# A change to a kernel

A Trainium2 kernel in raw Bass. Each change is traced through the code before it is run; then its result is given, and at the end why.

## The inputs

From the reference program:

~~~python
kernel_name = 'mk_seq_postln_d1_jaxref_r4_62a1d0'
~~~

The reference program's inputs, by name, type and shape:

~~~text
L0_attn_x: float32 [8, 512, 512]
L0_attn_in_proj_w: float32 [1536, 512]
L0_attn_in_proj_b: float32 [1536]
L0_attn_short_w: float32 [1536, 1, 3]
L0_attn_short_b: float32 [1536]
L0_attn_mlp_w0: float32 [64, 3]
L0_attn_mlp_b0: float32 [64]
L0_attn_sin_freq: float32 [1, 64]
L0_attn_mlp_w1: float32 [64, 64]
L0_attn_mlp_b1: float32 [64]
L0_attn_mlp_w2: float32 [64, 64]
L0_attn_mlp_b2: float32 [64]
L0_attn_mlp_w3: float32 [512, 64]
L0_attn_filter_bias: float32 [512]
L0_attn_out_proj_w: float32 [512, 512]
L0_attn_out_proj_b: float32 [512]
L0_ffn_wq_gate: int32 [1408, 512]
L0_ffn_s_gate: float32 [1408]
L0_ffn_wq_up: int32 [1408, 512]
L0_ffn_s_up: float32 [1408]
L0_ffn_wq_down: int32 [512, 1408]
L0_ffn_s_down: float32 [512]
~~~

## The kernel

This version passes the check below. Parts that the changes do not touch are left out, as marked.

~~~python
from contextlib import ExitStack
import concourse.bass as bass
from concourse import mybir
P = 128
NSEQ, L, D = 8, 512, 512
HID = 1408
TB = L // P
CB = D // P
HB = HID // P
TAPS = 3
ORDER = 64
EPS = 1e-5
ZERO_POINT = 128.0
V, X1, X0 = 0, 1, 2
COLS = {V: 2, X1: 1, X0: 0}
MAGIC = 12582912.0
TWO_PI = 6.283185307179586
TWO_PI_HI = 6.28125
PI_BELOW = 3.1415925
F32 = mybir.dt.float32
F32R = mybir.dt.float32r
F16 = mybir.dt.float16
BF16 = mybir.dt.bfloat16
I32 = mybir.dt.int32
ALU = mybir.AluOpType
ACT = mybir.ActivationFunctionType
def plan(i, attn, prev, ffn, tail):
    steps = []
    if attn or prev:
        steps += [("ip", 0, V)] * attn + [("conv", 0, V)] * attn
        steps += [("ip", 0, X1)] * attn
    if tail:
        steps += [("dn", -2, HB - 1)]
    steps += [("conv", 0, X1), ("v1", 0)] * attn
    if prev:
        steps += [("tp", -1, 0), ("ptsplit", -1, 0)]
    steps += [("ip", 0, X0), ("conv", 0, X0)] * attn
    if tail:
        steps += [("ln2", -2, 0), ("ln2", -2, 1), ("norm2", -2, 0), ("norm2", -2, 1)]
    if prev:
        steps += [("iv", -1, 0), ("tp", -1, 1), ("ptsplit", -1, 1), ("iv", -1, 1), ("z", -1)]
    steps += [("tv", 0), ("vsplit", 0), ("fw", 0), ("prod", 0, 0), ("prod", 0, 1)] * attn
    if prev:
        steps += [("op", -1, 0)]
    steps += [("prod", 0, 2)] * attn
    if prev:
        steps += [("resid", -1)] + [("op", -1, tb) for tb in range(1, TB)]
        steps += [("ln1", -1, 0), ("ln1", -1, 1), ("norm1", -1, 0), ("norm1", -1, 1)]
    if ffn and not attn:
        steps += [("x2t", -1, 0), ("x2split", -1, 0), ("x2t", -1, 1), ("x2split", -1, 1)]
        steps += [("x2t", -1, 2), ("x2split", -1, 2), ("x2t", -1, 3), ("x2split", -1, 3)]
        steps += [("gu", -1, 0), ("h", -1, 0)]
        for j in range(1, HB):
            steps += [("gu", -1, j), ("dn", -1, j - 1), ("h", -1, j)]
    if not attn:
        return steps
    share = {1: [0, 1], 2: [2, 3, 4, 5], 3: [6, 7, 8, 9, 10]}
    for c in range(1, CB):
        js = list(share[c]) if ffn else []
        pending = [js[0] - 1] if ffn and js[0] > 0 else []
        def gu():
            if js:
                j = js.pop(0)
                pending.append(j)
                return [("gu", -1, j)], [("h", -1, j)]
            return [], []
        def dn():
            return [("dn", -1, pending.pop(0))] if pending else []
        steps += [("ip", c, V), ("conv", c, V), ("ip", c, X1)]
        steps += dn()
        steps += [("conv", c, X1), ("v1", c)]
        if c > 1:
            g, h = gu()
            steps += g
        else:
            g, h = [], []
        steps += [("tp", c - 1, 0), ("ptsplit", c - 1, 0), ("ip", c, X0)] + h + [("conv", c, X0)]
        steps += [("iv", c - 1, 0)]
        if c == 3:
            steps += dn()
            g, h = gu()
            steps += g + h
        steps += [("tp", c - 1, 1), ("ptsplit", c - 1, 1)]
        if c > 1:
            steps += dn()
            g, h = gu()
            steps += g
        else:
            g, h = [], []
        steps += [("iv", c - 1, 1), ("z", c - 1)] + h
        if c == 1 and ffn:
            for tb in range(TB):
                steps += [("x2t", -1, tb), ("x2split", -1, tb)]
        if c == 3 and i != NSEQ - 1:
            for tb in range(TB):
                steps += [("xt", 0, tb), ("xsplit", 0, tb)]
        steps += [("tv", c), ("vsplit", c)]
        if c > 1:
            steps += dn()
        g, h = gu()
        steps += g + h + [("fw", c), ("prod", c, 0)]
        steps += dn()
        g, h = gu()
        steps += g + [("prod", c, 1)] + h + [("prod", c, 2)]
    return steps
PRODUCTS = [
# ... lines 107 to 110 left out
FIRST_TO_TARGET = {(2, 2, 0), (0, 2, 0)}
STEPS_BEFORE = [[0, 2], [6, 8], [12, 16]]
PROD_STEPS = 20
BANK_B_READ, BANK_A_READ = 4, 18
def build(nc, x, win, wout, wg, wu, wd, fwd, shifted, inv, decay, z_pos, w0, w1, w2, w3, net_cols, fbias,
          conv_w, conv_cols, gate_cols, up_cols, down_row, out_row, identity, out):
    ctx = ExitStack()
    with ctx:
        def sb(name, shape, dt):
            return ctx.enter_context(nc.sbuf_tensor(name, shape, dt))
        def sem(name):
            return ctx.enter_context(nc.semaphore(name))
        win_hi, win_lo = (sb(f"win_{n}", [P, CB, 3 * D], F32R) for n in ("hi", "lo"))
        wout_hi, wout_lo = (sb(f"wout_{n}", [P, CB, D], F32R) for n in ("hi", "lo"))
        wg_sb, wu_sb = (sb(f"w{n}_sb", [P, CB, HID], BF16) for n in "gu")
# ... lines 126 to 128 left out
        filt = sb("filt", [P, CB, TB, 2, P], F32)
        ident = sb("ident", [P, P], F32)
        down_scale = sb("down_scale", [P, D], F32)
        out_bias = sb("out_bias", [P, D], F32)
        taps = sb("taps", [P, 12, TAPS], F32)
# ... lines 134 to 139 left out
        x_tile = sb("x_tile", [P, 2, D], F32)
        xT_hi, xT_lo = (sb(f"xT_{n}", [P, CB, L], F32R) for n in ("hi", "lo"))
        cv = [sb("conv_v", [P, L], F32), sb("conv_x1", [P, L], F32)]
        cx0 = [sb(f"conv_x0_{n}", [P, L], F32) for n in range(2)]
        vT_hi, vT_lo = (sb(f"vT_{n}", [P, TB, P], F32R) for n in ("hi", "lo"))
        by_re = sb("by_re", [P, 2 * TB, P], F32)
        by_im = sb("by_im", [P, 2 * TB, P], F32)
        tmp = [sb(f"tmp_{n}", [P, 4, P], F32) for n in range(2)]
        pT_hi, pT_lo = (sb(f"pT_{n}", [P, 4, P], F32R) for n in ("hi", "lo"))
        z_hi, z_lo = (sb(f"z_{n}", [P, CB, L], F32R) for n in ("hi", "lo"))
        x2 = sb("x2", [P, TB, D], F32)
        x2T_hi, x2T_lo = (sb(f"x2T_{n}", [P, CB, L], F16) for n in ("hi", "lo"))
        hid = sb("hid", [P, L], F32)
        hid_hi, hid_lo = (sb(f"hid_{n}", [P, L], F32R) for n in ("hi", "lo"))
# ... lines 154 to 158 left out
        down = [ctx.enter_context(nc.psum_tensor(f"down{n}", [P, D], F32)) for n in range(TB)]
        gate_ps = ctx.enter_context(nc.psum_tensor("gate_ps", [P, L], F32))
        up_ps = ctx.enter_context(nc.psum_tensor("up_ps", [P, L], F32))
        bank = [ctx.enter_context(nc.psum_tensor(f"attn{n}", [P, 512], F32)) for n in range(2)]
        proj_bank = {V: bank[0], X1: bank[1], X0: bank[1]}
# ... lines 164 to 168 left out
        res_in = [sem(f"res_in{n}") for n in range(TB)]
        stored = [sem(f"stored{n}") for n in range(TB)]
        stage_hi, stage_used, int_used = sem("stage_hi"), sem("stage_used"), sem("int_used")
# ... lines 172 to 174 left out
        xt_ready, ip_ready, tv_ready, fw_ready = sem("xt_ready"), sem("ip_ready"), sem("tv_ready"), sem("fw_ready")
        tp_ready, iv_ready, op_ready = sem("tp_ready"), sem("iv_ready"), sem("op_ready")
        xt_hi_done, xt_lo_done = sem("xt_hi_done"), sem("xt_lo_done")
        tap2_done, tap1_done, conv_done, v1_done = sem("tap2_done"), sem("tap1_done"), sem("conv_done"), sem("v1_done")
        vt_hi_done, vt_lo_done = sem("vt_hi_done"), sem("vt_lo_done")
        prod_step = sem("prod_step")
# ... lines 181 to 183 left out
        res_biased, ln2_scaled = sem("res_biased"), sem("ln2_scaled")
        ln_sum, ln_stats, ln_part, ln_var, ln_rstd, ln_shift, ln_done = (
            [sem(f"ln{w}_{n}") for w in (1, 2)] for n in ("sum", "stats", "part", "var", "rstd", "shift", "done"))
        x2t_ready, x2t_hi_done, x2t_lo_done = sem("x2t_ready"), sem("x2t_hi_done"), sem("x2t_lo_done")
        gate_ready, up_ready, dn_done = sem("gate_ready"), sem("up_ready"), sem("dn_done")
        silu_done, h_done, h_hi_done, h_lo_done = sem("silu_done"), sem("h_done"), sem("h_hi_done"), sem("h_lo_done")
        def f32(ap):
            return ap.bitcast(F32)
# ... lines 192 to 198 left out
        for kb in range(CB):
            floats.append((wout[kb * P:(kb + 1) * P, :], D, wout_hi[:, kb, :], wout_lo[:, kb, :]))
        codes = []
        for src, dst in ((wg, wg_sb), (wu, wu_sb)):
# ... lines 203 to 208 left out
        NFLOAT, NCODE = len(floats), len(codes)
        def bodies(eng, run):
            run(0, plan(0, 1, 0, 0, 0))
            run(1, plan(1, 1, 1, 1, 0))
            with eng.Fori(2, NSEQ - 1) as i:
                run(i, plan(2, 1, 1, 1, 1))
            run(NSEQ - 1, plan(NSEQ - 1, 1, 1, 1, 1))
            run(NSEQ, plan(NSEQ, 0, 1, 1, 1))
            run(NSEQ + 1, plan(NSEQ + 1, 0, 0, 0, 1))
        block = ctx.enter_context(nc.Block())
        @block.sync
        def _(sp):
            def load_x(s, tb):
                n = s * TB + tb
                return sp.dma_start(x_tile[:, tb % 2, :], x[bass.ds(n * P, P), :] if not isinstance(n, int)
                                    else x[n * P:(n + 1) * P, :]).then_inc(x_in[tb % 2], 16)
# ... lines 225 to 238 left out
            for m, (src, cols, _) in enumerate(codes):
                n = NFLOAT + m
                if n - TB < NFLOAT:
                    sp.wait_ge(stage_used, n - TB + 1)
                else:
                    sp.wait_ge(int_used, n - TB - NFLOAT + 1)
                sp.dma_start(x2[:, n % TB, :cols].bitcast(I32), src).then_inc(staged[n % TB], 16)
            def run(i, steps):
                has = {(s[0], s[1]) for s in steps}
                residuals(i, has)
                if ("xt", 0) in has:
                    for tb in range(TB):
                        sp.wait_ge(xt_ready, TB * i + TB + tb - 1)
                        load_x(i + 1, tb)
            def residuals(i, has):
                for tb in range(TB):
                    if ("ln2", -2) in has:
                        s = i - 2
                        sp.wait_ge(ln_done[1], TB * s + tb + 1)
                        row = (s * TB + tb) * P
                        dst = out[row:row + P, :] if isinstance(row, int) else out[bass.ds(row, P), :]
                        sp.dma_start(dst, x2[:, tb, :]).then_inc(stored[tb], 16)
                for tb in range(TB):
                    if ("ln1", -1) in has:
                        s = i - 1
                        if ("ln2", -2) in has:
                            sp.wait_ge(stored[tb], 16 * (s - 1) + 16)
                        else:
                            sp.wait_ge(int_used, NCODE)
                        row = (s * TB + tb) * P
                        src = x[row:row + P, :] if isinstance(row, int) else x[bass.ds(row, P), :]
                        sp.dma_start(x2[:, tb, :], src).then_inc(res_in[tb], 16)
            bodies(sp, run)
            for tb in range(TB):
                sp.wait_ge(stored[tb], 16 * NSEQ)
        @block.scalar
        def _(act):
            A = nc.scalar.activation
# ... lines 277 to 291 left out
            def split_stage(n):
                src, cols, hi, _ = floats[n]
                act.wait_ge(staged[n % TB], 16 * (n // TB) + 16)
                A(hi, x2[:, n % TB, :cols], ACT.Copy).then_inc(stage_hi, 1)
            def xsplit(s, tb):
                act.wait_ge(xt_ready, TB * s + tb + 1)
                src = bank[tb % 2][:, :].rearrange("p (c t) -> p c t", c=CB)
                A(xT_hi[:, :, tb * P:(tb + 1) * P], src, ACT.Copy).then_inc(xt_hi_done, 1)
# ... lines 300 to 318 left out
            def conv(n, c, t):
# ... lines 320 to 329 left out
                for a, b in ((0, 1), (1, 2), (2, L)):
                    last = A(dst[:, a:b], proj_bank[t][:, a:b], ACT.Identity, scale=taps[:, q, 2:3],
                             bias=conv_bias[:, min(a, 2), q:q + 1])
                last.then_inc(tap2_done, 1)
            def run(i, steps):
                for kind, *at in steps:
                    if kind in ("conv", "vsplit", "ptsplit", "z"):
                        c = at[0]
                        n = CB * i + c
                    if kind == "conv":
                        conv(n, c, at[1])
                    elif kind == "vsplit":
                        act.wait_ge(tv_ready, n + 1)
                        if not isinstance(n, int) or n > 0:
                            act.wait_ge(fw_ready, 2 * n)
                        A(vT_hi[:, :, :].rearrange("p a b -> p (a b)"), bank[0][:, :], ACT.Copy).then_inc(vt_hi_done, 1)
                    elif kind == "ptsplit":
                        h = at[1]
                        act.wait_ge(tp_ready, 2 * n + h + 1)
                        if not isinstance(n, int) or 2 * n + h > 0:
                            act.wait_ge(iv_ready, 2 * n + h)
                        A(pT_hi[:, :, :].rearrange("p a b -> p (a b)"), bank[0][:, :], ACT.Copy).then_inc(pt_hi_done, 1)
                    elif kind == "z":
                        cc = c % CB
                        act.wait_ge(z_done, n + 1)
                        if not isinstance(n, int) or n >= CB:
                            act.wait_ge(op_ready, n - cc)
                        A(z_hi[:, cc, :], cx0[cc % 2][:, :], ACT.Copy).then_inc(z_hi_done, 1)
                    elif kind == "xsplit":
                        tb = at[1]
                        act.wait_ge(ip_ready, 3 * CB * (i + 1))
                        xsplit(i + 1, tb)
                    elif kind in ("norm1", "norm2"):
                        s, half, w = i + at[0], at[1], 0 if kind == "norm1" else 1
                        act.wait_ge(ln_shift[w], 2 * s + half + 1)
                        for tb in (2 * half, 2 * half + 1):
                            A(x2[:, tb, :], x2[:, tb, :], ACT.Identity, scale=rstd[:, w, tb:tb + 1],
                              bias=shift[:, w, tb:tb + 1]).then_inc(ln_done[w], 1)
                    elif kind == "x2split":
                        s, tb = i + at[0], at[1]
                        act.wait_ge(x2t_ready, TB * s + tb + 1)
                        src = x2t_bank[tb][:, :].rearrange("p (c t) -> p c t", c=CB)
                        A(x2T_hi[:, :, tb * P:(tb + 1) * P], src, ACT.Copy).then_inc(x2t_hi_done, 1)
                    elif kind == "h":
                        s, j = i + at[0], at[1]
                        m = HB * s + j
                        act.wait_ge(gate_ready, m + 1)
                        if not isinstance(m, int) or m > 0:
                            act.wait_ge(h_lo_done, m)
                        A(hid[:, :], gate_ps[:, :], ACT.Silu, scale=gate_scale[:, j:j + 1]).then_inc(silu_done, 1)
                        act.wait_ge(h_done, m + 1)
                        if not isinstance(m, int) or m > 0:
                            act.wait_ge(dn_done, m)
                        A(hid_hi[:, :], hid[:, :], ACT.Copy).then_inc(h_hi_done, 1)
            bodies(act, run)
        @block.gpsimd
        def _(pool):
            G = nc.gpsimd
            G.memset(minus_half[:, :], -0.5).then_inc(half_set, 1)
            def convert(m0, count):
                for m in range(m0, min(m0 + count, NCODE)):
                    n, (_, cols, dst) = NFLOAT + m, codes[m]
                    pool.wait_ge(staged[n % TB], 16 * (n // TB) + 16)
                    G.tensor_scalar(dst, x2[:, n % TB, :cols].bitcast(I32), -ZERO_POINT, 1.0, ALU.add, ALU.mult)\
                     .then_inc(int_used, 1)
                return count
            def run(i, steps):
                converted = 0
                for kind, *at in steps:
                    if kind not in ("v1", "resid", "z", "ln1", "ln2") and (kind, at[-1]) != ("prod", 2):
                        continue
                    if kind in ("v1", "prod", "z"):
                        c = at[0]
                        n = CB * i + c
                    if kind == "v1":
                        pool.wait_ge(conv_done, 3 * n + 2)
                        G.tensor_tensor(cv[V][:, :], cv[V][:, :], cv[X1][:, :], ALU.mult).then_inc(v1_done, 1)
                    elif kind == "prod":
                        pool.wait_ge(prod_step, PROD_STEPS * (n + 1))
                        re, im = by_re[:, :, :].rearrange("p (i r) f -> p i r f", r=2), \
                            by_im[:, :, :].rearrange("p (i r) f -> p i r f", r=2)
                        G.tensor_tensor(re[:, :, 0, :], re[:, :, 0, :], im[:, :, 1, :], ALU.subtract)
                        G.tensor_tensor(re[:, :, 1, :], re[:, :, 1, :], im[:, :, 0, :], ALU.add).then_inc(spec_done, 1)
                    elif kind == "z":
                        cc = c % CB
                        pool.wait_ge(z_hi_done, n + 1)
                        G.tensor_tensor(z_lo[:, cc, :], cx0[cc % 2][:, :], f32(z_hi[:, cc, :]), ALU.subtract)\
                         .then_inc(z_lo_done, 1)
                    elif kind == "resid":
                        s = i + at[0]
                        for tb in range(TB):
                            pool.wait_ge(res_in[tb], 16 * s + 16)
                            if isinstance(s, int) and s == 0:
                                pool.wait_ge(late_in, 32)
                            G.tensor_tensor(x2[:, tb, :], x2[:, tb, :], out_bias[:, :], ALU.add).then_inc(res_biased, 1)
                    elif kind in ("ln1", "ln2"):
                        s, half, w = i + at[0], at[1], 0 if kind == "ln1" else 1
                        pool.wait_ge(ln_var[w], 2 * s + half + 1)
                        hs = slice(2 * half, 2 * half + 2)
                        G.tensor_tensor(rstd[:, w, hs], var_eps[:, w, hs], minus_half[:, :], ALU.pow)\
                         .then_inc(ln_rstd[w], 1)
                    if isinstance(i, int) and i == 0:
                        converted += convert(converted, 4)
            bodies(pool, run)
        @block.vector
        def _(dve):
            Vv = nc.vector
            TT, STT, TS = Vv.tensor_tensor, Vv.scalar_tensor_tensor, Vv.tensor_scalar
            def split_stage(n):
                _, cols, hi, lo = floats[n]
                dve.wait_ge(stage_hi, n + 1)
                TT(lo, x2[:, n % TB, :cols], f32(hi), ALU.subtract).then_inc(stage_used, 1)
            def xsplit(s, tb):
                dve.wait_ge(xt_hi_done, TB * s + tb + 1)
                src = bank[tb % 2][:, :].rearrange("p (c t) -> p c t", c=CB)
                ts = slice(tb * P, (tb + 1) * P)
                TT(xT_lo[:, :, ts], src, f32(xT_hi[:, :, ts]), ALU.subtract).then_inc(xt_lo_done, 1)
# ... lines 447 to 491 left out
            def products(n, c, part, seq, has_tail):
# ... lines 493 to 499 left out
                if part == 0 and c == 0 and has_tail:
                    dve.wait_ge(ln_sum[1], TB * (seq - 1))
                for k, (j, blocks, d) in enumerate(PRODUCTS[part]):
                    u = bank[1 - j // 2][:, :2 * P * blocks].rearrange("p (a f) -> p a f", f=P)
                    rows = slice(2 * (j + d), 2 * (j + d) + 2 * blocks)
                    base = PROD_STEPS * n + STEPS_BEFORE[part][k]
                    for r, (acc, t) in enumerate(((by_re, tmp[0]), (by_im, tmp[1]))):
                        re_or_im = filt[:, c, d, r:r + 1, :].to_broadcast([P, 2 * blocks, P])
                        if (j, blocks, d) in FIRST_TO_TARGET:
                            TT(acc[:, rows, :], u, re_or_im, ALU.mult).then_inc(prod_step, 1)
                        else:
                            dve.wait_ge(prod_step, base + r - 1)
                            TT(t[:, :2 * blocks, :], u, re_or_im, ALU.mult).then_inc(prod_step, 1)
                    if (j, blocks, d) not in FIRST_TO_TARGET:
                        for r, (acc, t) in enumerate(((by_re, tmp[0]), (by_im, tmp[1]))):
                            dve.wait_ge(prod_step, base + r + 1)
                            TT(acc[:, rows, :], acc[:, rows, :], t[:, :2 * blocks, :], ALU.add).then_inc(prod_step, 1)
            def run(i, steps):
                for kind, *at in steps:
# ... lines 519 to 521 left out
                    if kind == "conv":
                        t = at[1]
                        q = COLS[t] * CB + c
                        dst, src = cv[t] if t != X0 else cx0[c % 2], proj_bank[t]
                        dve.wait_ge(tap2_done, 3 * n + t + 1)
                        STT(out=dst[:, 1:], in0=src[:, :L - 1], scalar=taps[:, q, 1:2], in1=dst[:, 1:],
                            op0=ALU.mult, op1=ALU.add).then_inc(tap1_done, 1)
                        dve.wait_ge(tap1_done, 3 * n + t + 1)
                        STT(out=dst[:, 2:], in0=src[:, :L - 2], scalar=taps[:, q, 0:1], in1=dst[:, 2:],
                            op0=ALU.mult, op1=ALU.add).then_inc(conv_done, 1)
                    elif kind == "vsplit":
                        dve.wait_ge(vt_hi_done, n + 1)
# ... lines 534 to 542 left out
                    elif kind == "z":
                        dve.wait_ge(iv_ready, 2 * n + 2)
                        dve.wait_ge(conv_done, 3 * n + 3)
                        y = cx0[c % 2]
                        TT(y[:, :], bank[1][:, :], y[:, :], ALU.mult).then_inc(z_done, 1)
                    elif kind == "xsplit":
                        xsplit(i + 1, at[1])
                    elif kind == "ln1":
                        s, half = i + at[0], at[1]
                        for tb in (2 * half, 2 * half + 1):
                            dve.wait_ge(op_ready, TB * s + tb + 1)
                            dve.wait_ge(res_biased, TB * s + tb + 1)
                            TT(x2[:, tb, :], down[tb][:, :], x2[:, tb, :], ALU.add).then_inc(ln_sum[0], 1)
                        moments(0, s, half)
                    elif kind == "ln2":
                        s, half = i + at[0], at[1]
                        if half == 0:
                            dve.wait_ge(dn_done, HB * (s + 1))
                            if isinstance(s, int) and s == 0:
                                dve.wait_ge(late_in, 32)
                            if not (isinstance(i, int) and i > NSEQ):
                                dve.wait_ge(prod_step, PROD_STEPS * CB * i)
                        else:
                            dve.wait_ge(ln_sum[1], TB * s + 2)
                        ts = [t[:, :, :].rearrange("p a b -> p (a b)") for t in tmp]
                        for k, tb in enumerate((2 * half, 2 * half + 1)):
                            TT(ts[k], down[tb][:, :], down_scale[:, :], ALU.mult).then_inc(ln2_scaled, 1)
                        for k, tb in enumerate((2 * half, 2 * half + 1)):
                            dve.wait_ge(ln2_scaled, TB * s + tb + 1)
                            TT(x2[:, tb, :], x2[:, tb, :], ts[k], ALU.add).then_inc(ln_sum[1], 1)
                        moments(1, s, half)
                    elif kind in ("norm1", "norm2"):
# ... lines 575 to 594 left out
            def moments(w, s, half):
                tbs = (2 * half, 2 * half + 1)
                for tb in tbs:
                    dve.wait_ge(ln_sum[w], TB * s + tb + 1)
                    Vv.bn_stats(stats[:, w, tb, :], x2[:, tb, :]).then_inc(ln_stats[w], 1)
                hs = slice(2 * half, 2 * half + 2)
                even, odd = stats[:, w, hs, 0:3], stats[:, w, hs, 3:6]
                done = 5 * (2 * s + half)
                dve.wait_ge(ln_stats[w], TB * s + 2 * half + 2)
                TT(mean_gap[:, w, hs], even[:, :, 1], odd[:, :, 1], ALU.subtract).then_inc(ln_part[w], 1)
                TT(mean_twice[:, w, hs], even[:, :, 1], odd[:, :, 1], ALU.add).then_inc(ln_part[w], 1)
                TT(square_sum[:, w, hs], even[:, :, 2], odd[:, :, 2], ALU.add).then_inc(ln_part[w], 1)
                dve.wait_ge(ln_part[w], done + 1)
                STT(out=mean_gap[:, w, hs], in0=mean_gap[:, w, hs], scalar=0.25, in1=mean_gap[:, w, hs],
                    op0=ALU.mult, op1=ALU.mult).then_inc(ln_part[w], 1)
                dve.wait_ge(ln_part[w], done + 3)
                TS(square_sum[:, w, hs], square_sum[:, w, hs], 1.0 / D, EPS, ALU.mult, ALU.add).then_inc(ln_part[w], 1)
                dve.wait_ge(ln_part[w], done + 5)
                TT(var_eps[:, w, hs], square_sum[:, w, hs], mean_gap[:, w, hs], ALU.add).then_inc(ln_var[w], 1)
            bodies(dve, run)
        @block.tensor
        def _(pe):
            mm = nc.tensor.matmul
            def three(out_ap, terms):
                last, n = None, len(terms)
                for k, (ah, al, bh, bl) in enumerate(terms):
                    mm(out_ap, ah, bh, start=k == 0, stop=False)
                    mm(out_ap, ah, bl, start=False, stop=False)
                    last = mm(out_ap, al, bh, start=False, stop=k == n - 1)
                return last
            def transpose_x(s, tb):
                pe.wait_ge(x_in[tb % 2], 16 * (2 * s + tb // 2) + 16)
                for c in range(CB):
                    last = nc.tensor.transpose(bank[tb % 2][:, c * P:(c + 1) * P], x_tile[:, tb % 2, c * P:(c + 1) * P],
                                               ident[:, :])
                last.then_inc(xt_ready, 1)
# ... lines 631 to 655 left out
                    def k_of(e):
                        return (by_re if e < 2 else by_im)[:, 4 * (e % 2) + c, :]
# ... lines 658 to 662 left out
            def run(i, steps):
                attn = any(s[0] == "ip" for s in steps)
                for kind, *at in steps:
# ... lines 666 to 669 left out
                    if kind == "ip":
# ... lines 671 to 674 left out
                        elif t == V:
                            if c == 0:
                                pe.wait_ge(xt_lo_done, TB * (i + 1))
                            pe.wait_ge(prod_step, PROD_STEPS * (n - 1) + BANK_B_READ)
                        elif t == X1:
                            if first:
                                pe.wait_ge(stage_used, 10)
                            else:
                                pe.wait_ge(prod_step, PROD_STEPS * (n - 1) + BANK_A_READ)
                        else:
                            if first:
                                pe.wait_ge(stage_used, 14)
                            pe.wait_ge(conv_done, 3 * n + 2)
                        cs = slice(COLS[t] * D + c * P, COLS[t] * D + (c + 1) * P)
                        three(proj_bank[t][:, :], [(win_hi[:, kb, cs], win_lo[:, kb, cs], xT_hi[:, kb, :], xT_lo[:, kb, :])
                                                   for kb in range(CB)]).then_inc(ip_ready, 1)
                    elif kind == "tv":
                        pe.wait_ge(v1_done, n + 1)
# ... lines 693 to 713 left out
                    elif kind == "tp":
# ... lines 715 to 723 left out
                        for k in range(4):
                            last = nc.tensor.transpose(bank[0][:, k * P:(k + 1) * P], by_re[:, 4 * h + k, :], ident[:, :])
                        last.then_inc(tp_ready, 1)
                    elif kind == "iv":
                        h = at[1]
                        pe.wait_ge(pt_lo_done, 2 * n + h + 1)
                        if h == 0 and attn:
                            pe.wait_ge(conv_done, 3 * (n + 1) + 3)
                        for ii in range(2):
                            dst = bank[1][:, (2 * h + ii) * P:(2 * h + ii + 1) * P]
                            last = three(dst, [(pT_hi[:, 2 * ii + r, :], pT_lo[:, 2 * ii + r, :], inv_hi[:, r, :],
                                                inv_lo[:, r, :]) for r in range(2)])
                        last.then_inc(iv_ready, 1)
                    elif kind == "xt":
                        tb = at[1]
# ... lines 739 to 756 left out
                    elif kind == "x2t":
                        s, tb = i + at[0], at[1]
                        pe.wait_ge(ln_done[0], TB * s + tb + 1)
                        if tb >= 2:
                            pe.wait_ge(x2t_lo_done, TB * s + tb - 1)
                        elif not (isinstance(s, int) and s == 0):
                            pe.wait_ge(h_done, HB * s)
                        for c in range(CB):
                            last = nc.tensor.transpose(x2t_bank[tb][:, c * P:(c + 1) * P], x2[:, tb, c * P:(c + 1) * P],
                                                       ident[:, :])
                        last.then_inc(x2t_ready, 1)
                    elif kind == "gu":
                        s, j = i + at[0], at[1]
# ... lines 770 to 819 left out
    def columns(v, n):
        return v.reshape(n, P).T
# ... lines 822 to 834 left out
ORDER_OF_ARGUMENTS = ["x", "win", "wout", "wg", "wu", "wd", "fwd", "shifted", "inv", "decay", "z_pos", "w0", "w1", "w2",
                      "w3", "net_cols", "fbias", "conv_w", "conv_cols", "gate_cols", "up_cols", "down_row", "out_row",
                      "identity"]
def kernel(**inputs):
    import concourse.bacc as _bacc
    from concourse import mybir as _mybir
    from concourse.bass_utils import run_bass_kernel_spmd as _run
    arrays = {**shape_constants(), **layouts(inputs)}
    nc = _bacc.Bacc("TRN2", target_bir_lowering=False, num_devices=1, dynamic_dma_scratch_size=1024)
    args = [nc.dram_tensor(f"in_{n}", arrays[n].shape, _mybir.dt.from_np(arrays[n].dtype), kind="ExternalInput").ap()
            for n in ORDER_OF_ARGUMENTS]
    out = nc.dram_tensor("out", (NSEQ * L, D), _mybir.dt.float32, kind="ExternalOutput").ap()
    build(nc, *args, out)
    r = _run(nc, [{f"in_{n}": arrays[n] for n in ORDER_OF_ARGUMENTS}], core_ids=[0])
    return r.results[0]["out"].reshape(NSEQ, L, D)
~~~

## The check

Each version is built for the chip and then run in the instruction-level simulator with its race detector on. The run must end, and the outputs must be finite and agree with the reference within bounds. A version can fail by a data race, a semaphore race, a deadlock, NaN or inf, wrong values, a read of memory that it has not written, or a refusal by the build. The simulator fills memory that was never written with NaN and refuses most reads of bytes that still belong to an earlier tile.

## Change 1, to the kernel above

~~~diff
--- before.py
+++ after.py
@@ -25,83 +25,54 @@
 ALU = mybir.AluOpType
 ACT = mybir.ActivationFunctionType
 def plan(i, attn, prev, ffn, tail):
-    steps = []
-    if attn or prev:
-        steps += [("ip", 0, V)] * attn + [("conv", 0, V)] * attn
-        steps += [("ip", 0, X1)] * attn
-    if tail:
-        steps += [("dn", -2, HB - 1)]
+    steps = [("ip", 0, V), ("conv", 0, V), ("ip", 0, X1)] * attn
+    steps += [("dn", -2, HB - 1)] * tail
     steps += [("conv", 0, X1), ("v1", 0)] * attn
-    if prev:
-        steps += [("tp", -1, 0), ("ptsplit", -1, 0)]
+    steps += [("tp", -1, 0), ("ptsplit", -1, 0)] * prev
     steps += [("ip", 0, X0), ("conv", 0, X0)] * attn
-    if tail:
-        steps += [("ln2", -2, 0), ("ln2", -2, 1), ("norm2", -2, 0), ("norm2", -2, 1)]
-    if prev:
-        steps += [("iv", -1, 0), ("tp", -1, 1), ("ptsplit", -1, 1), ("iv", -1, 1), ("z", -1)]
-    steps += [("tv", 0), ("vsplit", 0), ("fw", 0), ("prod", 0, 0), ("prod", 0, 1)] * attn
-    if prev:
-        steps += [("op", -1, 0)]
-    steps += [("prod", 0, 2)] * attn
-    if prev:
-        steps += [("resid", -1)] + [("op", -1, tb) for tb in range(1, TB)]
-        steps += [("ln1", -1, 0), ("ln1", -1, 1), ("norm1", -1, 0), ("norm1", -1, 1)]
-    if ffn and not attn:
-        steps += [("x2t", -1, 0), ("x2split", -1, 0), ("x2t", -1, 1), ("x2split", -1, 1)]
-        steps += [("x2t", -1, 2), ("x2split", -1, 2), ("x2t", -1, 3), ("x2split", -1, 3)]
-        steps += [("gu", -1, 0), ("h", -1, 0)]
-        for j in range(1, HB):
-            steps += [("gu", -1, j), ("dn", -1, j - 1), ("h", -1, j)]
+    steps += [("iv", -1, 0), ("tp", -1, 1), ("ptsplit", -1, 1), ("iv", -1, 1), ("z", -1), ("resid", -1)] * prev
+    steps += [("tv", 0), ("vsplit", 0), ("fw", 0)] * attn
+    steps += [("ln2", -2, 0), ("ln2", -2, 1), ("norm2", -2, 0), ("norm2", -2, 1)] * tail
+    steps += [("prod", 0, 0), ("prod", 0, 1), ("prod", 0, 2)] * attn
+    steps += [("op", -1, tb) for tb in range(TB)] * prev
+    ln1 = [("ln1", -1, 0), ("ln1", -1, 1)] * prev
+    norm1 = [("norm1", -1, 0), ("norm1", -1, 1)] * prev
+    x2t = [step for tb in range(TB) for step in (("x2t", -1, tb), ("x2split", -1, tb))] * ffn
     if not attn:
+        steps += ln1 + norm1 + x2t
+        for j in range(HB if ffn else 0):
+            steps += [("gu", -1, j)] + [("dn", -1, j - 1)] * (j > 0) + [("h", -1, j)]
         return steps
-    share = {1: [0, 1], 2: [2, 3, 4, 5], 3: [6, 7, 8, 9, 10]}
-    for c in range(1, CB):
-        js = list(share[c]) if ffn else []
-        pending = [js[0] - 1] if ffn and js[0] > 0 else []
-        def gu():
-            if js:
-                j = js.pop(0)
-                pending.append(j)
-                return [("gu", -1, j)], [("h", -1, j)]
-            return [], []
-        def dn():
-            return [("dn", -1, pending.pop(0))] if pending else []
-        steps += [("ip", c, V), ("conv", c, V), ("ip", c, X1)]
-        steps += dn()
-        steps += [("conv", c, X1), ("v1", c)]
-        if c > 1:
-            g, h = gu()
-            steps += g
+    steps += [("ip", 1, V), ("conv", 1, V), ("ip", 1, X1), ("conv", 1, X1), ("v1", 1), ("ip", 1, X0),
+              ("tp", 0, 0), ("ptsplit", 0, 0)] + ln1[:1]
+    steps += [("conv", 1, X0), ("iv", 0, 0)] + ln1[1:]
+    steps += [("tp", 0, 1), ("ptsplit", 0, 1)] + norm1 + [("iv", 0, 1), ("z", 0), ("tv", 1), ("vsplit", 1), ("fw", 1)]
+    steps += [("prod", 1, 0)] + x2t + [("prod", 1, 1)]
+    steps += [("gu", -1, 0)] * ffn + [("prod", 1, 2)]
+    steps += [("h", -1, 0), ("gu", -1, 1), ("dn", -1, 0), ("h", -1, 1)] * ffn
+    def gate_up(j):
+        return [("gu", -1, j)] * ffn
+    def hidden(j):
+        return [("h", -1, j)] * ffn
+    def downs(j):
+        return [("dn", -1, j)] * ffn
+    for c, (a, b, k, e, f) in ((2, (2, 3, 4, None, 5)), (3, (6, 7, 8, 9, 10))):
+        steps += [("ip", c, V), ("conv", c, V)] + downs(a - 1) + gate_up(a)
+        steps += [("ip", c, X1)] + hidden(a) + [("conv", c, X1), ("v1", c), ("tp", c - 1, 0), ("ptsplit", c - 1, 0)]
+        steps += downs(a) + [("ip", c, X0), ("conv", c, X0)] + gate_up(b) + [("iv", c - 1, 0)] + hidden(b)
+        steps += [("tp", c - 1, 1), ("ptsplit", c - 1, 1)] + downs(b) + gate_up(k) + [("iv", c - 1, 1), ("z", c - 1)]
+        if c == CB - 1 and i != NSEQ - 1:
+            steps += [("xt", 0, 0), ("xsplit", 0, 0)] + hidden(k) + [("xt", 0, 1), ("xsplit", 0, 1)]
+            steps += downs(k) + [("xt", 0, 2), ("xsplit", 0, 2), ("xt", 0, 3), ("xsplit", 0, 3)]
         else:
-            g, h = [], []
-        steps += [("tp", c - 1, 0), ("ptsplit", c - 1, 0), ("ip", c, X0)] + h + [("conv", c, X0)]
-        steps += [("iv", c - 1, 0)]
-        if c == 3:
-            steps += dn()
-            g, h = gu()
-            steps += g + h
-        steps += [("tp", c - 1, 1), ("ptsplit", c - 1, 1)]
-        if c > 1:
-            steps += dn()
-            g, h = gu()
-            steps += g
+            steps += hidden(k)
+            if c == CB - 1:
+                steps += downs(k)
+        if c == CB - 1:
+            steps += gate_up(e) + [("tv", c), ("vsplit", c)] + hidden(e) + downs(e)
         else:
-            g, h = [], []
-        steps += [("iv", c - 1, 1), ("z", c - 1)] + h
-        if c == 1 and ffn:
-            for tb in range(TB):
-                steps += [("x2t", -1, tb), ("x2split", -1, tb)]
-        if c == 3 and i != NSEQ - 1:
-            for tb in range(TB):
-                steps += [("xt", 0, tb), ("xsplit", 0, tb)]
-        steps += [("tv", c), ("vsplit", c)]
-        if c > 1:
-            steps += dn()
-        g, h = gu()
-        steps += g + h + [("fw", c), ("prod", c, 0)]
-        steps += dn()
-        g, h = gu()
-        steps += g + [("prod", c, 1)] + h + [("prod", c, 2)]
+            steps += [("tv", c), ("vsplit", c)] + downs(k)
+        steps += [("fw", c), ("prod", c, 0)] + gate_up(f) + [("prod", c, 1)] + hidden(f) + [("prod", c, 2)]
     return steps
 PRODUCTS = [
     [(2, 2, 0), (2, 1, 1)],
@@ -109,9 +80,10 @@
     [(0, 2, 2), (0, 1, 3)],
 ]
 FIRST_TO_TARGET = {(2, 2, 0), (0, 2, 0)}
-STEPS_BEFORE = [[0, 2], [6, 8], [12, 16]]
-PROD_STEPS = 20
-BANK_B_READ, BANK_A_READ = 4, 18
+STEPS_BEFORE = [[0, 2], [5, 7], [10, 13]]
+SUMS_BEFORE = [[None, 0], [None, 1], [2, 3]]
+PROD_STEPS, IM_SUMS = 16, 4
+BANK_B_READ, BANK_A_READ = 4, 15
 def build(nc, x, win, wout, wg, wu, wd, fwd, shifted, inv, decay, z_pos, w0, w1, w2, w3, net_cols, fbias,
           conv_w, conv_cols, gate_cols, up_cols, down_row, out_row, identity, out):
     ctx = ExitStack()
@@ -150,6 +122,8 @@
         x2 = sb("x2", [P, TB, D], F32)
         x2T_hi, x2T_lo = (sb(f"x2T_{n}", [P, CB, L], F16) for n in ("hi", "lo"))
         hid = sb("hid", [P, L], F32)
+        res_extra = sb("res_extra", [P, D], F32)
+        residual = [x_tile[:, 0, :], x_tile[:, 1, :], hid[:, :], res_extra[:, :]]
         hid_hi, hid_lo = (sb(f"hid_{n}", [P, L], F32R) for n in ("hi", "lo"))
         stats = sb("stats", [P, 2, TB, 6], F32)
         mean_gap, mean_twice, square_sum, var_eps = (
@@ -160,7 +134,7 @@
         gate_ps = ctx.enter_context(nc.psum_tensor("gate_ps", [P, L], F32))
         up_ps = ctx.enter_context(nc.psum_tensor("up_ps", [P, L], F32))
         bank = [ctx.enter_context(nc.psum_tensor(f"attn{n}", [P, 512], F32)) for n in range(2)]
-        proj_bank = {V: bank[0], X1: bank[1], X0: bank[1]}
+        proj_bank = [{V: bank[0], X1: gate_ps, X0: up_ps}] * 2 + [{V: bank[0], X1: bank[1], X0: bank[1]}] * 2
         x2t_bank = [gate_ps, up_ps, gate_ps, up_ps]
         consts_in, taps_in, late_in = sem("consts_in"), sem("taps_in"), sem("late_in")
         decay_in = sem("decay_in")
@@ -177,7 +151,7 @@
         xt_hi_done, xt_lo_done = sem("xt_hi_done"), sem("xt_lo_done")
         tap2_done, tap1_done, conv_done, v1_done = sem("tap2_done"), sem("tap1_done"), sem("conv_done"), sem("v1_done")
         vt_hi_done, vt_lo_done = sem("vt_hi_done"), sem("vt_lo_done")
-        prod_step = sem("prod_step")
+        prod_step, im_sum = sem("prod_step"), sem("im_sum")
         spec_done = sem("spec_done")
         pt_hi_done, pt_lo_done = sem("pt_hi_done"), sem("pt_lo_done")
         z_done, z_hi_done, z_lo_done = sem("z_done"), sem("z_hi_done"), sem("z_lo_done")
@@ -245,29 +219,37 @@
                 sp.dma_start(x2[:, n % TB, :cols].bitcast(I32), src).then_inc(staged[n % TB], 16)
             def run(i, steps):
                 has = {(s[0], s[1]) for s in steps}
-                residuals(i, has)
+                if ("resid", -1) in steps:
+                    load_residuals(i)
+                if ("ln2", -2, 0) in steps:
+                    store_outputs(i)
                 if ("xt", 0) in has:
                     for tb in range(TB):
                         sp.wait_ge(xt_ready, TB * i + TB + tb - 1)
+                        if ("resid", -1) in steps and tb < 2:
+                            sp.wait_ge(ln_sum[0], TB * (i - 1) + tb + 1)
                         load_x(i + 1, tb)
-            def residuals(i, has):
+            def load_residuals(i):
+                s = i - 1
                 for tb in range(TB):
-                    if ("ln2", -2) in has:
-                        s = i - 2
-                        sp.wait_ge(ln_done[1], TB * s + tb + 1)
-                        row = (s * TB + tb) * P
-                        dst = out[row:row + P, :] if isinstance(row, int) else out[bass.ds(row, P), :]
-                        sp.dma_start(dst, x2[:, tb, :]).then_inc(stored[tb], 16)
+                    if tb < 2:
+                        if tb == 0:
+                            sp.wait_ge(xt_ready, TB * NSEQ if isinstance(i, int) and i == NSEQ else TB * (i + 1))
+                    elif not (isinstance(i, int) and i == 1):
+                        if tb == 2:
+                            sp.wait_ge(h_lo_done, HB * s)
+                        else:
+                            sp.wait_ge(ln_sum[0], TB * s)
+                    row = (s * TB + tb) * P
+                    src = x[row:row + P, :] if isinstance(row, int) else x[bass.ds(row, P), :]
+                    sp.dma_start(residual[tb], src).then_inc(res_in[tb], 16)
+            def store_outputs(i):
+                s = i - 2
                 for tb in range(TB):
-                    if ("ln1", -1) in has:
-                        s = i - 1
-                        if ("ln2", -2) in has:
-                            sp.wait_ge(stored[tb], 16 * (s - 1) + 16)
-                        else:
-                            sp.wait_ge(int_used, NCODE)
-                        row = (s * TB + tb) * P
-                        src = x[row:row + P, :] if isinstance(row, int) else x[bass.ds(row, P), :]
-                        sp.dma_start(x2[:, tb, :], src).then_inc(res_in[tb], 16)
+                    sp.wait_ge(ln_done[1], TB * s + tb + 1)
+                    row = (s * TB + tb) * P
+                    dst = out[row:row + P, :] if isinstance(row, int) else out[bass.ds(row, P), :]
+                    sp.dma_start(dst, x2[:, tb, :]).then_inc(stored[tb], 16)
             bodies(sp, run)
             for tb in range(TB):
                 sp.wait_ge(stored[tb], 16 * NSEQ)
@@ -328,7 +310,7 @@
                     act.wait_ge(z_lo_done, n - 1)
                     act.wait_ge(z_hi_done, n - 1)
                 for a, b in ((0, 1), (1, 2), (2, L)):
-                    last = A(dst[:, a:b], proj_bank[t][:, a:b], ACT.Identity, scale=taps[:, q, 2:3],
+                    last = A(dst[:, a:b], proj_bank[c][t][:, a:b], ACT.Identity, scale=taps[:, q, 2:3],
                              bias=conv_bias[:, min(a, 2), q:q + 1])
                 last.then_inc(tap2_done, 1)
             def run(i, steps):
@@ -376,6 +358,8 @@
                         act.wait_ge(gate_ready, m + 1)
                         if not isinstance(m, int) or m > 0:
                             act.wait_ge(h_lo_done, m)
+                        if j == 0:
+                            act.wait_ge(ln_sum[0], TB * s + 3)
                         A(hid[:, :], gate_ps[:, :], ACT.Silu, scale=gate_scale[:, j:j + 1]).then_inc(silu_done, 1)
                         act.wait_ge(h_done, m + 1)
                         if not isinstance(m, int) or m > 0:
@@ -396,7 +380,7 @@
             def run(i, steps):
                 converted = 0
                 for kind, *at in steps:
-                    if kind not in ("v1", "resid", "z", "ln1", "ln2") and (kind, at[-1]) != ("prod", 2):
+                    if kind not in ("v1", "prod", "resid", "z", "ln1", "ln2"):
                         continue
                     if kind in ("v1", "prod", "z"):
                         c = at[0]
@@ -405,7 +389,21 @@
                         pool.wait_ge(conv_done, 3 * n + 2)
                         G.tensor_tensor(cv[V][:, :], cv[V][:, :], cv[X1][:, :], ALU.mult).then_inc(v1_done, 1)
                     elif kind == "prod":
+                        part = at[1]
+                        for k, (j, blocks, d) in enumerate(PRODUCTS[part]):
+                            if (j, blocks, d) in FIRST_TO_TARGET:
+                                continue
+                            rows = slice(2 * (j + d), 2 * (j + d) + 2 * blocks)
+                            pool.wait_ge(prod_step, PROD_STEPS * n + STEPS_BEFORE[part][k] + 2)
+                            sums = IM_SUMS * n + SUMS_BEFORE[part][k]
+                            if not (isinstance(sums, int) and sums == 0):
+                                pool.wait_ge(im_sum, sums)
+                            G.tensor_tensor(by_im[:, rows, :], by_im[:, rows, :], tmp[1][:, :2 * blocks, :], ALU.add)\
+                             .then_inc(im_sum, 1)
+                        if part != 2:
+                            continue
                         pool.wait_ge(prod_step, PROD_STEPS * (n + 1))
+                        pool.wait_ge(im_sum, IM_SUMS * (n + 1))
                         re, im = by_re[:, :, :].rearrange("p (i r) f -> p i r f", r=2), \
                             by_im[:, :, :].rearrange("p (i r) f -> p i r f", r=2)
                         G.tensor_tensor(re[:, :, 0, :], re[:, :, 0, :], im[:, :, 1, :], ALU.subtract)
@@ -421,7 +419,7 @@
                             pool.wait_ge(res_in[tb], 16 * s + 16)
                             if isinstance(s, int) and s == 0:
                                 pool.wait_ge(late_in, 32)
-                            G.tensor_tensor(x2[:, tb, :], x2[:, tb, :], out_bias[:, :], ALU.add).then_inc(res_biased, 1)
+                            G.tensor_tensor(residual[tb], residual[tb], out_bias[:, :], ALU.add).then_inc(res_biased, 1)
                     elif kind in ("ln1", "ln2"):
                         s, half, w = i + at[0], at[1], 0 if kind == "ln1" else 1
                         pool.wait_ge(ln_var[w], 2 * s + half + 1)
@@ -503,17 +501,20 @@
                     u = bank[1 - j // 2][:, :2 * P * blocks].rearrange("p (a f) -> p a f", f=P)
                     rows = slice(2 * (j + d), 2 * (j + d) + 2 * blocks)
                     base = PROD_STEPS * n + STEPS_BEFORE[part][k]
-                    for r, (acc, t) in enumerate(((by_re, tmp[0]), (by_im, tmp[1]))):
-                        re_or_im = filt[:, c, d, r:r + 1, :].to_broadcast([P, 2 * blocks, P])
-                        if (j, blocks, d) in FIRST_TO_TARGET:
-                            TT(acc[:, rows, :], u, re_or_im, ALU.mult).then_inc(prod_step, 1)
-                        else:
-                            dve.wait_ge(prod_step, base + r - 1)
-                            TT(t[:, :2 * blocks, :], u, re_or_im, ALU.mult).then_inc(prod_step, 1)
-                    if (j, blocks, d) not in FIRST_TO_TARGET:
-                        for r, (acc, t) in enumerate(((by_re, tmp[0]), (by_im, tmp[1]))):
-                            dve.wait_ge(prod_step, base + r + 1)
-                            TT(acc[:, rows, :], acc[:, rows, :], t[:, :2 * blocks, :], ALU.add).then_inc(prod_step, 1)
+                    re_k, im_k = (filt[:, c, d, r:r + 1, :].to_broadcast([P, 2 * blocks, P]) for r in range(2))
+                    if (j, blocks, d) in FIRST_TO_TARGET:
+                        TT(by_re[:, rows, :], u, re_k, ALU.mult).then_inc(prod_step, 1)
+                        TT(by_im[:, rows, :], u, im_k, ALU.mult).then_inc(prod_step, 1)
+                    else:
+                        dve.wait_ge(prod_step, base)
+                        TT(tmp[0][:, :2 * blocks, :], u, re_k, ALU.mult).then_inc(prod_step, 1)
+                        sums = IM_SUMS * n + SUMS_BEFORE[part][k]
+                        if not (isinstance(sums, int) and sums == 0):
+                            dve.wait_ge(im_sum, sums)
+                        TT(tmp[1][:, :2 * blocks, :], u, im_k, ALU.mult).then_inc(prod_step, 1)
+                        dve.wait_ge(prod_step, base + 1)
+                        TT(by_re[:, rows, :], by_re[:, rows, :], tmp[0][:, :2 * blocks, :], ALU.add)\
+                            .then_inc(prod_step, 1)
             def run(i, steps):
                 for kind, *at in steps:
                     if kind in ("conv", "vsplit", "ptsplit", "z", "prod"):
@@ -522,7 +523,7 @@
                     if kind == "conv":
                         t = at[1]
                         q = COLS[t] * CB + c
-                        dst, src = cv[t] if t != X0 else cx0[c % 2], proj_bank[t]
+                        dst, src = cv[t] if t != X0 else cx0[c % 2], proj_bank[c][t]
                         dve.wait_ge(tap2_done, 3 * n + t + 1)
                         STT(out=dst[:, 1:], in0=src[:, :L - 1], scalar=taps[:, q, 1:2], in1=dst[:, 1:],
                             op0=ALU.mult, op1=ALU.add).then_inc(tap1_done, 1)
@@ -552,7 +553,11 @@
                         for tb in (2 * half, 2 * half + 1):
                             dve.wait_ge(op_ready, TB * s + tb + 1)
                             dve.wait_ge(res_biased, TB * s + tb + 1)
-                            TT(x2[:, tb, :], down[tb][:, :], x2[:, tb, :], ALU.add).then_inc(ln_sum[0], 1)
+                            if isinstance(s, int) and s == 0:
+                                dve.wait_ge(int_used, NCODE)
+                            else:
+                                dve.wait_ge(stored[tb], 16 * s)
+                            TT(x2[:, tb, :], down[tb][:, :], residual[tb], ALU.add).then_inc(ln_sum[0], 1)
                         moments(0, s, half)
                     elif kind == "ln2":
                         s, half = i + at[0], at[1]
@@ -562,6 +567,7 @@
                                 dve.wait_ge(late_in, 32)
                             if not (isinstance(i, int) and i > NSEQ):
                                 dve.wait_ge(prod_step, PROD_STEPS * CB * i)
+                                dve.wait_ge(im_sum, IM_SUMS * CB * i)
                         else:
                             dve.wait_ge(ln_sum[1], TB * s + 2)
                         ts = [t[:, :, :].rearrange("p a b -> p (a b)") for t in tmp]
@@ -679,14 +685,19 @@
                         elif t == X1:
                             if first:
                                 pe.wait_ge(stage_used, 10)
-                            else:
+                            elif c >= 2:
                                 pe.wait_ge(prod_step, PROD_STEPS * (n - 1) + BANK_A_READ)
+                            elif c == 1:
+                                pe.wait_ge(conv_done, 3 * n)
+                            elif not (isinstance(i, int) and i == 1):
+                                pe.wait_ge(h_done, HB * (i - 1))
                         else:
                             if first:
                                 pe.wait_ge(stage_used, 14)
-                            pe.wait_ge(conv_done, 3 * n + 2)
+                            if c >= 2:
+                                pe.wait_ge(conv_done, 3 * n + 2)
                         cs = slice(COLS[t] * D + c * P, COLS[t] * D + (c + 1) * P)
-                        three(proj_bank[t][:, :], [(win_hi[:, kb, cs], win_lo[:, kb, cs], xT_hi[:, kb, :], xT_lo[:, kb, :])
+                        three(proj_bank[c][t][:, :], [(win_hi[:, kb, cs], win_lo[:, kb, cs], xT_hi[:, kb, :], xT_lo[:, kb, :])
                                                    for kb in range(CB)]).then_inc(ip_ready, 1)
                     elif kind == "tv":
                         pe.wait_ge(v1_done, n + 1)
@@ -727,7 +738,7 @@
                     elif kind == "iv":
                         h = at[1]
                         pe.wait_ge(pt_lo_done, 2 * n + h + 1)
-                        if h == 0 and attn:
+                        if h == 0 and c >= 1:
                             pe.wait_ge(conv_done, 3 * (n + 1) + 3)
                         for ii in range(2):
                             dst = bank[1][:, (2 * h + ii) * P:(2 * h + ii + 1) * P]
@@ -759,7 +770,9 @@
                         pe.wait_ge(ln_done[0], TB * s + tb + 1)
                         if tb >= 2:
                             pe.wait_ge(x2t_lo_done, TB * s + tb - 1)
-                        elif not (isinstance(s, int) and s == 0):
+                        elif attn:
+                            pe.wait_ge(conv_done, 3 * (CB * i + 1) + 3)
+                        else:
                             pe.wait_ge(h_done, HB * s)
                         for c in range(CB):
                             last = nc.tensor.transpose(x2t_bank[tb][:, c * P:(c + 1) * P], x2[:, tb, c * P:(c + 1) * P],
~~~

### Trace

1. Hunks in order.
- `plan`: the step lists are rebuilt. `resid` moves ahead of `tv`, `ln2` goes after `fw`, all `op` steps follow `prod`, and `ln1` moves into chunk 1.
- Product constants: 20 steps become 16, with a new `im_sum` of 4 per chunk.
- `res_extra` and the list `residual`, which aliases `x_tile[:, 0]`, `x_tile[:, 1]`, `hid` and `res_extra`.
- `proj_bank` is now per chunk: chunks 0 and 1 use `gate_ps`/`up_ps` for X1/X0.
- SP: `load_residuals` and `store_outputs` replace `residuals`, and `load_x` gains a wait on `ln_sum[0]`.
- ACT: `conv` source bank; `h` at j=0 waits `ln_sum[0]`.
- Pool: imaginary sums move here; `resid` biases `residual[tb]`.
- DVE: products, `ln1` operands and waits, `ln2` wait on `im_sum`.
- PE: waits in `ip`, `iv`, `x2t`.

2. Product counts. A first-to-target entry makes 2 steps on `prod_step`, any other makes 3. Starts are 0,2 / 5,7 / 10,13, total 16, matching `STEPS_BEFORE`. Bank 0 (j=2) is last read at step 4, and bank 1 (j=0) at 13+2=15, so `BANK_B_READ, BANK_A_READ = 4, 15` holds.

3. Is `tmp[1]` overwritten while Pool still adds from it? DVE runs `dve.wait_ge(im_sum, sums)` before that write. For n=1, part 0, sums=4, so all four sums of chunk 0 are done. Pool waits base+2, which is after both temporaries are written. The spectrum step waits 16(n+1) and 4(n+1). `ln2` reuses `tmp` and waits `IM_SUMS * CB * i`. Pool is the only incrementer of `im_sum`. These waits cover the temporaries.

4. Pool `continue` for parts 0 and 1 skips `convert`. In i=0 the calls that reach it are 4 v1, 4 part-2 prod and 3 z, 11 as before. Where DVE performs the remaining stage splits is left out, so whether a convert can hold up an imaginary sum cannot be settled here.

5. `gate_ps`/`up_ps` under chunks 0 and 1. For i=2, c=0, X1 waits `h_done` ≥ HB*(i-1) = 11, the last hidden step of sequence 0, after which both banks are read out. For c=1, X1 waits `conv_done` ≥ 3n, so chunk 0 is finished, and X0 follows on the same queue. `x2t` with attention waits `conv_done` ≥ 3(4i+1)+3, chunk 1 complete. At i=1 the FFN has not yet run, and iteration 0's own later steps order chunk 1. Any setup use of these banks is left out.

6. `iv` with `c >= 1`: chunks -1 and 0 overlap projections held in gate/up, not bank 1. For `iv` of 1 and 2, the next chunk's X0 is in bank 1 and the wait remains. The PE binding of `c` is left out.

7. `hid` as a residual: SP waits `h_lo_done` ≥ HB*s, which covers sequence s-1. ACT at j=0 waits `ln_sum[0]` ≥ TB*s+3, so residual block 2 has been consumed before Silu overwrites it. `res_extra` waits `ln_sum[0]` ≥ TB*s, its previous reader. Both are closed.

8. `x_tile` as a residual. Who orders a residual load behind the previous residual's readers? The load itself has only, at tb=0,
`sp.wait_ge(xt_ready, TB * NSEQ if isinstance(i, int) and i == NSEQ else TB * (i + 1))`.
Middle trip, i=3: run(2) has `xt`, so SP first passes `sp.wait_ge(ln_sum[0], TB * (i - 1) + tb + 1)`, values 5 and 6, for tb 0 and 1 before `load_x(3, tb)`. Sequence 1's residual is therefore consumed. Then run(3) waits `xt_ready` ≥ 16, meaning sequence 3's tiles are transposed out. The middle trips are sound, and they depend on the `load_x` wait.

9. Last trips. Plan 7 excludes `xt` by `if c == CB - 1 and i != NSEQ - 1`. So SP's run(7) is `load_residuals(7)` (sequence 6 into `x_tile`), `store_outputs(7)`, and nothing else. No wait on `ln_sum[0]` for sequence 6 occurs there.
SP's run(8) begins with `load_residuals(8)`. At tb=0 it waits `xt_ready` ≥ TB*NSEQ = 32. Sequence 7's fourth transpose belongs to the `xt` steps of iteration 6, so 32 was reached before iteration 7, and run(7)'s own load already waited for 32. The wait holds nothing back. `residual[0]` and `residual[1]` are then loaded with sequence 7; the `h_lo_done` wait at tb=2 comes only after both are issued.

10. Can `store_outputs(7)` supply the order? It waits `ln_done[1]` ≥ TB*5+tb+1, up to 24, from `norm2` of sequence 5. In plan 7 the `ln2`/`norm2` steps come before `prod` of chunk 0. Sequence 6's `ln1` is placed after `op` and after `("ptsplit", 0, 0)` in chunk 1. On DVE, `ln2` therefore precedes three product parts, chunk 1's V and X1 convs, and only then
`TT(x2[:, tb, :], down[tb][:, :], residual[tb], ALU.add)`.
That read also needs `op_ready` ≥ 25 for tb=0. Nothing makes SP wait for it. The store puts its sources in `x2` and does not touch `x_tile`.

11. Did Pool's biasing finish earlier? Pool's `resid` at i=7 precedes its `ln2` steps, and `norm2` needs `ln_rstd`, so the bias of sequence 6 is ahead of the stores. Sequence 7's extra `res_in` increments thus come after the wait for 112 has passed. The remaining unordered pair is the SP DMA write of `x_tile[:, 0, :]` and `x_tile[:, 1, :]` against the DVE `ln1` reads of sequence 6. The Trainium skill's overview says engines run in parallel and synchronize only through semaphores. No semaphore joins these two.

12. Timing makes it more than formal: SP is free when norm2 of sequence 5 ends, while DVE still has all of chunk 0's products and part of chunk 1 to do. The new rows would likely land first, giving sequence 6 the unbiased input rows of sequence 7, a finite but wrong value as a second consequence.

13. Remaining: `x2` in `ln1` waits `stored[tb]` ≥ 16*s, and for sequence 0 `int_used` ≥ NCODE. Plan 9 reduces to `dn`, `ln2` and `norm2`. No cycle appears in the printed waits.

14. Weighing: the only fault found is the residual load of run(8) into `x_tile`, unordered with sequence 6's `ln1` on every schedule. The race detector should report it before any output comparison. Left-out setup waits are a lesser uncertainty. The forecast is a data race.

Verdict before the run: it fails with a data race (chance of passing: 4 in 100).

### Result

The version failed with a data race.

~~~text
RaceCondition: Single-core race (core 0)
READ(x_tile) without proper synchronization with prior op WRITE(x_tile) that updates res_in0 to 128, but this READ only waited on res_in0 >= 112. The prior op is SDMA packets on HWDGE queue of SP (qSPDynamicHW) engines 0,1,2,3,4,5,6,7,8,9,10,11,12,13,14,15 (#141 on engine 0).
Prior Instruction I-352 :  SP DMACopy wait:S[xt_ready]>=32 out=[dt.float32@x_tile_set:[[1024, 128], [1, 512]]] in=[dt.float32@in_x_set+1835008:[[512, 128], [1, 512]]] queue=qSPDynamicHW mode=Copy oob_is_err=True cce_op=AluOpType.bypass single_packet=False ant_dge_precooked=True  update:S[res_in0]+=16
Current Instruction I-3443 : DVE TensorTensor wait:S[stored0]>=96 out=[dt.float32@x2_set:[[2048, 128], [1, 512]]] in=[dt.float32@down0_set:[[512, 128], [1, 512]], dt.float32@x_tile_set:[[1024, 128], [1, 512]]] op=AluOpType.add  update:S[ln1_sum]++1
~~~

## Trying a fix

Step 9 found this fault. I-352 is run(8)'s load into `x_tile`, raising `res_in0` to 128; I-3443 is sequence 6's `ln1` read, ordered through 112. `xt_ready` >= 32 orders neither. That last load needs both readers finished: `ln_sum[0]` >= 26, on SP.

~~~diff
--- before.py
+++ after.py
@@ -236,4 +236,6 @@
                         if tb == 0:
                             sp.wait_ge(xt_ready, TB * NSEQ if isinstance(i, int) and i == NSEQ else TB * (i + 1))
+                            if isinstance(i, int) and i == NSEQ:
+                                sp.wait_ge(ln_sum[0], TB * (s - 1) + 2)
                     elif not (isinstance(i, int) and i == 1):
                         if tb == 2:
~~~

At i=8, s is 7, so the wait is 26: sequence 6's blocks 0 and 1 have been read. DVE's earlier `res_biased` waits also place Pool's `res_in` waits before the new loads. Iteration 7 needs nothing from run(8), so no cycle is added. Earlier trips keep their `load_x` waits. The remaining risk is a fault in plans 8 or 9 that this one hid, since the left-out waits there cannot be checked; passing is likely. Chance of passing: 88 in 100.

The patched version passed the check.

The run confirms that a wait on the last readers removes the reported race, and no further fault showed; the patched version was not run on a chip. The patch cures the fault. One wait for 26 also holds block 0 behind block 1's reader; waits for 25 and 26 inside the loop would serve (not run).

## Why change 1 failed

The rule, from the Trainium skill's overview, is that engines are ordered only through semaphores. The wait for `xt_ready` >= 32 counts transposes that do not depend on sequence 6's `ln1`, so it says nothing of those reads. In the first kernel residuals went into `x2` behind `stored` (behind `int_used` for sequence 0), so `x_tile` was not shared. On a chip the DMA could replace rows before DVE reads them (not run there).

The trace in hindsight. Steps 9 and 10 decided it, and they hold. The message calls the DMA write the prior op, which bears out the likely order in step 12; the values that would result were not run. That DVE still has all of chunk 0's products to do when norm2 ends is not forced by the printed code, since DVE may begin them while ACT runs norm2. Steps 2, 4, 5, 6, 7 and 11 rest in part on left-out lines: the middle row of `PRODUCTS`, DVE's other work (with the raising of `h_done` and `h_lo_done`), any setup use of the banks, the binding of `c`, and `ln_shift`. The passing run of the patched version settles those doubts only for the checker. The trace named no second independent fault.

To carry over. When a buffer gets a second use whose reuse order is inherited from a wait inside a conditional step, trace the trips where that step is absent, and check that the remaining waits, directly or through other engines, still put the new write after the buffer's last reader.
